# A change to a kernel

A Trainium2 kernel in raw Bass. Each change is traced through the code before it is run; then its result is given, and at the end why.

## The inputs

From the reference program:

~~~python
kernel_name = 'mk_gnn_preln_d4_gnn_r8_3bf275'
~~~

The reference program's inputs, by name, type and shape:

~~~text
x: float32 [6250, 64]
src: int32 [200000]
dst: int32 [200000]
edge_type_8: int32 [200000]
edge_weight: float32 [200000]
L0_gnn_w1: float32 [64, 64]
L0_gnn_b1: float32 [64]
L0_gnn_w2: float32 [64, 64]
L0_gnn_b2: float32 [64]
L1_gnn_W1: float32 [128, 64]
L1_gnn_b1: float32 [64]
L1_gnn_W2: float32 [64, 64]
L1_gnn_b2: float32 [64]
L2_gnn_W_self: float32 [64, 64]
L2_gnn_b_self: float32 [64]
L2_gnn_W_neigh: float32 [64, 64]
L2_gnn_b_neigh: float32 [64]
L3_gnn_basis1: float32 [4, 64, 64]
L3_gnn_comp1: float32 [8, 4]
L3_gnn_root1: float32 [64, 64]
L3_gnn_bias1: float32 [64]
L3_gnn_basis2: float32 [4, 64, 64]
L3_gnn_comp2: float32 [8, 4]
L3_gnn_root2: float32 [64, 64]
L3_gnn_bias2: float32 [64]
~~~

## The kernel

This version passes the check below. Parts that the changes do not touch are left out, as marked.

~~~python
import concourse.bass as bass
from concourse import mybir
from contextlib import ExitStack
N = 6250
E = 200000
D = 64
T = 8
NB = 4
P = 128
J = 50
NPAD = P * J
ST = 2
GH = 2
G = ST * GH
SH = P * GH
SC = ST * SH
K = 8
KD = 4
NI = -(-E // (SC * K))
NS = NI * K
EP = NS * SC
EH = EP // ST
NCH = NS * G
AW = D + T
JG = 10
NG = J // JG
# ... lines 27 to 31 left out
ROUND = 1.5 * 2.0 ** 23
# ... lines 33 to 37 left out
NGRP = -(-(NC + NPAD // WN) // P)
TP = NGRP * P
BS = P // WN
# ... lines 41 to 46 stand in the diff
               edge_w1, edge_b1, edge_w2, edge_b2,
               self_wT, self_b, neigh_wT, neigh_b,
               basis1, comp1, root1, bias1, basis2, comp2, root2, bias2, out):
    f32, f16, bf16, i32 = mybir.dt.float32, mybir.dt.float16, mybir.dt.bfloat16, mybir.dt.int32
    ALU = mybir.AluOpType
    ACT = mybir.ActivationFunctionType
    AX = mybir.AxisListType
    tab = nc.dram_tensor("node_table", [NPAD, D], f32).ap()
    ytab = nc.dram_tensor("typed_table", [NPAD * T, D], f32).ap()
    spread = nc.dram_tensor("spread_table", [EP + NPAD, AW], f32).ap()
    scans = nc.dram_tensor("scan_rows", [EP, D], f32).ap()
# ... lines 58 to 63 stand in the diff
            return ctx.enter_context(nc.sbuf_tensor(name, shape, dt))
        def sem(name):
            return ctx.enter_context(nc.semaphore(name))
        src_i = sb("src_i", [P, NCH + K * G], i32)
        srct_i = sb("srct_i", [P, NCH + K * G], i32)
        wgt_inv = sb("wgt_inv", [P, 2 * NCH])
        wgt_s, inv_s = wgt_inv[:, 0:NCH], wgt_inv[:, NCH:2 * NCH]
        keep0 = wgt_inv[:, 0:TP // 2].bitcast(bf16)
        hi_s = sb("hi_s", [P, NCH], f16)
        lo_s = sb("lo_s", [P, NCH], f16)
        xs = sb("xs", [P, J, D])
        hs = sb("hs", [P, J, D])
        ws = sb("ws", [P, J, D])
        big = sb("big", [P, 2 * J * D + J * AW])
# ... lines 78 to 91 left out
            return t[:, :, :].rearrange("p j d -> p (j d)")[:, n * w:n * w + w]
        dst_e, fa = part(es, 0), part(es, 1)
        fb, typ_e = part(rs, 0), part(rs, 1)
# ... lines 95 to 102 stand in the diff
        iota_r = sb("iota_r", [P, CW, HQ], f16)
        ones16 = sb("ones16", [P, 1], bf16)
        zeroes = sb("zeroes", [P, 1])
        nid = sb("nid", [P, J])
        typc = sb("typc", [P, 1])
        pair = sb("pair", [P, ST])
# ... lines 109 to 118 left out
        idx = sb("idx", [P, K, G], i32)
        gat = sb("gat", [P, K, GH, ST, D])
        flags = sb("flags", [P, 2, KD, SH], bf16)
        keep = flags[:, 0, :, :]
        typb = flags[:, 1, :, :]
# ... lines 124 to 129 stand in the diff
        row_k = sb("row_superchunk", [P, J])
        cross = sb("cross", [P, J])
        mid = sb("mid", [P, D])
        share = sb("share", [P, JG, D])
        crow = [sb(f"crow{n}", [P, P]) for n in range(2)]
        oh = sb("oh", [P, 2, HB // HQ, P, HQ], f16)
        ol = sb("ol", [P, 2, HB // HQ, CW, HQ], f16)
# ... lines 137 to 160 left out
        fil, fit, tpr, hsm, zed = (shared[:, a:a + c].rearrange("p (b n) -> p b n", b=2)
# ... lines 162 to 170 left out
        def bank(n, w=512):
            return ps[:, 512 * n:512 * n + w]
# ... lines 173 to 183 left out
        s_v = sem("vector_chain")
# ... lines 185 to 214 left out
        s_bbk = sem("block_scans_transposed_back")
        s_srw = sem("slot_rows_kept")
# ... lines 217 to 222 stand in the diff
        s_pre = sem("partition_prefix_summed")
        s_endi = sem("end_index_ready")
# ... lines 225 to 228 left out
        s_gat = [sem(f"rows_gathered{k}") for k in range(K)]
        s_scl = sem("rows_scaled")
        s_turn = sem("rows_transposed")
# ... lines 232 to 234 left out
        s_dump = [sem(f"scan_rows_dumped{h}") for h in range(KD // 2)]
        s_keep = [sem(f"keep_loaded{h}") for h in range(KD // 2)]
        s_axe = [sem(f"spread_rows_loaded{h}") for h in range(KD // 2)]
# ... lines 238 to 246 left out
        s_zed = sem("edge_mlp_rectified")
        s_wsum = sem("inverse_counts_summed")
        s_wev = sem("inverse_counts_kept")
# ... lines 250 to 266 left out
        MLP = 1
        PADDED = [s for s in range(NS - K, NS) if EH + s * SH >= E]
# ... lines 269 to 272 left out
        def nth(q):
            return q - 1
# ... lines 275 to 307 left out
        def since(eng, semaphore, value):
            if not isinstance(value, int) or value > 0:
                eng.wait_ge(semaphore, value)
        def steps(eng, count, per, body, lag=0, tail=0):
# ... lines 312 to 322 left out
        def eights(eng, body, lag=0, tail=0):
# ... lines 324 to 333 left out
            for n in range(lag):
                unit(NI, n, lambda m, n=n: m > n)
        def lagged(c, n, lag):
            return (c if n >= lag else c - 1), (n - lag) % K
        def flags_loaded(q, h, i):
            return 32 * (nth(q) * NI + (NI if q > MLP else 0) + i)
        def dense(eng, body, trail):
            def unit(g):
                body(g, lambda m: not isinstance(g, int) or g >= m, lambda m: not isinstance(g, int) or g + m < NGRP)
# ... lines 343 to 346 left out
            for g in range(NGRP - 2, NGRP):
                unit(g)
# ... lines 349 to 357 stand in the diff
        n_w = 2 * len(bd) + len(bias) + 2 + 6
        block = ctx.enter_context(nc.Block())
        @block.sync
        def _(sp):
            sp.dma_start(src_i[:, 0:NCH], src).then_inc(s_edge, 16)
            sp.dma_start(fst[:, :].bitcast(i32).unsqueeze(2),
# ... lines 364 to 377 left out
            sp.dma_start(keep0[0:AW, :], keep_d.rearrange("g u -> (g u)")[None, :].to_broadcast([AW, TP])).then_inc(s_kpl, 16)
            sp.wait_ge(s_zs, 1)
            for n, (w, b) in {"g1": (gcn_w1, gcn_b1), "g2": (gcn_w2, gcn_b2),
# ... lines 381 to 385 left out
                if b is not None:
                    sp.dma_start(bias[n][:, :], b[None, :].to_broadcast([P, D])).then_inc(s_w, 16)
            for h in range(ST):
                sp.dma_start(eb2[D * h:D * h + D, :], edge_b2[:, None]).then_inc(s_w, 16)
            for n, (ba, co) in enumerate(((basis1, comp1), (basis2, comp2))):
                for h in range(2):
                    sp.dma_start(bas[n][D * h:D * h + D, :, :], ba.rearrange("b i o -> i b o")).then_inc(s_w, 16)
                sp.dma_start(com[n][:, :, :], co[None, :, :].to_broadcast([P, T, NB])).then_inc(s_w, 16)
            for t in range(ST):
                for a in range(4):
                    n = 4 * t + a
# ... lines 397 to 402 stand in the diff
            sp.dma_start(ax, sums_d[0:NPAD, :].rearrange("(p j) d -> p j d", j=J)).then_inc(s_ax, 16)
            sp.dma_start(wgt_s, wgt).then_inc(s_wgt, 16)
            def table(q, rows):
                for g in range(NG):
                    c = slice(g * JG, g * JG + JG)
                    sp.wait_ge(s_tabrdy, (q - 1) * NG + g + 1)
                    sp.dma_start(tab.rearrange("(p j) d -> p j d", j=J)[:, c, :], rows[:, c, :]).then_inc(s_tab, 16)
            def typed_table(m):
                rows = ytab.rearrange("(p j t) d -> p j (t d)", j=J, t=T)
                for y in range(J // 5):
                    c = 5 * y + 5
                    sp.wait_ge(s_ya, m * J + c)
                    sp.dma_start(rows[:, 5 * y:c, :], ysl[:, y % 2, :, :]).then_inc(s_yd[y % 2], 16)
            def load_flags(s, h, n_rows, w):
                slots = keep8[:, KD * h:KD * h + KD, :] if n_rows == 1 else flags[:, :, 2 * h:2 * h + 2, :]
                for n in range(ST):
                    row = flags_d[0:n_rows, bass.ds(n * EH + s * SH, w * SH)][None, :, :].to_broadcast([D, n_rows, w * SH])
                    if n_rows == 1:
                        to = slots[D * n:D * n + D, :, :].rearrange("d k n -> d (k n)").unsqueeze(1)
                    else:
                        to = slots[D * n:D * n + D, :, :, :].rearrange("d r k n -> d r (k n)")
                    sp.dma_start(to, row).then_inc(s_keep[h], 16)
            def load_spread(s, h):
# ... lines 426 to 432 stand in the diff
                    if q == MLP:
                        load_flags(2 * h, h, 2, 2)
                        load_spread(2 * h, h)
                    else:
                        load_flags(KD * h, h, 1, KD)
                def within(s):
                    return not isinstance(s, int) or s < NS
                def step(s, c, n, live):
                    if q != MLP and n % KD == 0 and live(KD) and within(s + KD):
                        sp.wait_ge(s_scan, nth(q) * NS + s)
                        load_flags(s + KD, 1 - n // KD, 1, KD)
                    if q == MLP and n % 2 == 0 and within(s + KD):
                        sp.wait_ge(s_axc, s + 2)
                        load_spread(s + KD, n // 2 % 2)
# ... lines 447 to 452 stand in the diff
                sp.dma_start(mid[:, :], scans[MIDROW:MIDROW + 1, :].to_broadcast([P, D])).then_inc(s_mid, 16)
            table(1, ws)
            edge_pass(1)
            table(2, hs)
# ... lines 457 to 461 left out
            for g in range(NG):
                c = slice(g * JG, g * JG + JG)
                sp.wait_ge(s_fin, g + 1)
                sp.dma_start(out.rearrange("(p j) d -> p j d", j=J)[:, c, :], ws[0:N // J, c, :]).then_inc(s_out, 16)
            for h in range(KD // 2):
# ... lines 467 to 469 left out
        def _(pool):
            loose = {"allow_small_or_imprecise_dtypes": True}
# ... lines 472 to 477 stand in the diff
            nc.gpsimd.memset(ones16[:, :], 1.0)
            nc.gpsimd.memset(zeroes[:, :], 0.0)
            nc.gpsimd.memset(ones[:, :], 1.0).then_inc(s_iota, 1)
            nc.gpsimd.memset(ident[:, :], 0.0)
            nc.gpsimd.memset(lower[:, :], 0.0).then_inc(s_const, 1)
            pool.wait_ge(s_const, 1)
            nc.gpsimd.affine_select(out=ident[:, :], in_=ident[:, :], compare_op=ALU.not_equal, fill=1.0,
                                    base=0, pattern=[[-1, P]], channel_multiplier=1)
            nc.gpsimd.affine_select(out=lower[:, :], in_=lower[:, :], compare_op=ALU.is_ge, fill=1.0,
                                    base=0, pattern=[[-1, P]], channel_multiplier=1).then_inc(s_const, 1)
# ... lines 488 to 504 left out
            def sums(rows, result):
                w = D // 2
                while w:
                    to = ws[:, :, 0:w] if w > 1 else result.unsqueeze(2)
                    follow(nc.gpsimd.tensor_tensor(to, rows[:, :, 0:w], rows[:, :, w:2 * w], ALU.add))
                    rows, w = ws, w // 2
# ... lines 511 to 532 left out
            def gather_chunks(x):
                nc.gpsimd.indirect_dma_start(chk[:, :], None, ctab[:, :],
                                             bass.IndirectOffsetOnAxis(ap=chunk_i[:, x:x + 1], axis=0)).then_inc(s_chk, 16)
# ... lines 536 to 540 left out
            for b in range(2):
                pool.wait_ge(s_ctd[b], 16 * 2 * ST)
# ... lines 543 to 551 left out
            def edge_pass(q):
                table = tab if q < 3 else ytab
                if q < 3:
                    pool.wait_ge(s_tab, 16 * q * NG)
# ... lines 556 to 558 left out
                def step(s, c, k, live):
                    pool.wait_ge(s_idx, nth(q) * IDXF + s + 1)
                    since(pool, s_turn, nth(q) * NS + s - (K - 1))
                    pool.sem_inc(s_go_pool, 1)
# ... lines 563 to 568 stand in the diff
                eights(pool, step, tail=1)
                for h in range(KD // 2):
                    pool.wait_ge(s_dump[h], 32 * NI * q)
                if q == MLP:
                    pool.wait_ge(s_endi, 1)
                for j in range(J):
                    nc.gpsimd.indirect_dma_start(es[:, j, :], None, scans[:, :],
                                                 bass.IndirectOffsetOnAxis(ap=end_i[:, j:j + 1], axis=0)
                                                 ).then_inc(s_ends[j // JG], 16)
            pool.wait_ge(s_zero, 16 * zero_parts)
            for j in range(J):
                if j % JG == 0:
                    pool.wait_ge(s_sprd, j // JG + 1)
                nc.gpsimd.indirect_dma_start(spread[:, :], bass.IndirectOffsetOnAxis(ap=start_i[:, j:j + 1], axis=0),
# ... lines 583 to 586 left out
        def _(act):
# ... lines 588 to 599 left out
            def keep_transposed(name, g):
# ... lines 601 to 603 left out
                nc.scalar.copy(tsl[:, c % 2, :], wide(c % 2)).then_inc(s_lc, 1)
            def typed(m, g, some=range(JG)):
                for j in range(g * JG + some[0], g * JG + some[-1] + 1):
# ... lines 607 to 609 left out
                    nc.scalar.copy(ysl[:, y % 2, j % 5, :], bank(4 + j % 2)).then_inc(s_ya, 1)
            def group(g):
                return slice(g * JG, g * JG + JG)
            def edge_pass(q):
                lag = 3 if q == MLP else 1
                def step(s, c, n, live):
                    b, k = n % 2, n % KD
                    if q == MLP and live(0):
                        act.wait_ge(s_axe[k // 2], 16 * (c * 2 + n // KD + 1))
                        since(act, s_turn, nth(q) * NS + s - 1)
                        for to, first in ((axf, 0), (axl, T)):
                            last = nc.scalar.copy(to[:, b, :, :, :].rearrange("p g t d -> p t g d"),
                                                  axe[:, k, :, :, first:first + D])
                        last.then_inc(s_axc, 1)
                    if q == MLP and live(1):
                        act.wait_ge(s_hsum, s)
# ... lines 626 to 636 stand in the diff
                        act.wait_ge(s_back, nth(q) * NS + s - lag + 1)
                        since(act, s_dump[k1 // 2], 16 * (nth(q) * NI * 2 + c1 * 2 + n1 // KD))
                        nc.scalar.copy(dmp[:, k1, :, :, :],
                                       bank(2 + k1 % 2, G * D).rearrange("p (g t d) -> p t g d", g=GH, t=ST)
                                       ).then_inc(s_evac, 1)
                        if k1 % 2:
                            act.wait_ge(s_evac, nth(q) * NS + s - lag + 1)
                            act.dma_start(scans[bass.ds((s - lag - 1) * SC, 2 * SC), :].rearrange("(p r) d -> p (r d)", p=P),
# ... lines 645 to 648 left out
            for n in range(4 * ST):
                for g in range(GH):
                    m = GH * n + g
                    act.wait_ge(s_ctt, m + 1)
                    since(act, s_ctd[n % 2], 16 * (n // 2))
# ... lines 654 to 659 stand in the diff
                act.wait_ge(s_kt, g + 1)
                if live:
                    act.wait_ge(s_soh, 8 * g + 4 * h - 4)
                nc.scalar.copy(keys[:, :, h * BS:h * BS + BS],
                               bank(6, 3 * P).rearrange("p (f u) -> p f u", f=3)[:, :, h * BS:h * BS + BS]).then_inc(s_key, 1)
            def keep_slot_rows(b, h, live):
                act.wait_ge(s_bbk, b + 1)
                if live is not None:
                    act.wait_ge(s_slot[h], 16 * live)
                nc.scalar.copy(srw[:, h, :], bank(7, AW)).then_inc(s_srw, 1)
# ... lines 670 to 693 left out
            for t in range(NG + 2):
# ... lines 695 to 700 left out
                if t < NG:
                    act.wait_ge(s_le, PLAIN.index(("g1", t)) + 1)
                    nc.scalar.activation(hs[:, group(t), :], hs[:, group(t), :], ACT.Gelu).then_inc(s_go, 1)
# ... lines 704 to 733 left out
        def _(dve):
            v = nc.vector
            chained, roots = [0], [0]
            def link(ins):
                chained[0] += 1
                ins.then_inc(s_v, 1)
                dve.wait_ge(s_v, chained[0])
# ... lines 741 to 748 left out
            def rows(a, n=J):
# ... lines 750 to 771 left out
            def end_rows(q, g):
                c = group(g)
                dve.wait_ge(s_mid, 16 * q)
                link(v.tensor_tensor(share[:, :, :], rows(mid, JG), cols(cross[:, c], JG), ALU.mult))
                dve.wait_ge(s_ends[g], 16 * JG * q)
                link(v.tensor_tensor(es[:, c, :], es[:, c, :], share[:, :, :], ALU.max if q == MLP else ALU.add))
            def split(f, q, r):
                link(v.tensor_scalar(q, f, 1.0 / J, -(J - 1) / (2.0 * J), ALU.mult, ALU.add))
                link(v.tensor_scalar(q, q, ROUND, None, ALU.add))
                link(v.tensor_scalar(q, q, ROUND, None, ALU.subtract))
                link(v.scalar_tensor_tensor(out=r, in0=q, scalar=-float(J), in1=f, op0=ALU.mult, op1=ALU.add))
            dve.wait_ge(s_edge, 16)
            link(v.tensor_copy(fa, src_i[:, 0:NCH]))
# ... lines 785 to 790 stand in the diff
            dve.wait_ge(s_iota, 1)
            def onehots(to, ids, vals):
                n, w = vals.shape[0], ids.shape[1]
                return v.tensor_tensor(to, ids.unsqueeze(1).to_broadcast([n, HB // HQ, w, HQ]),
                                       vals.rearrange("p (q i) -> p q i", i=HQ).unsqueeze(2).to_broadcast([n, HB // HQ, w, HQ]),
                                       ALU.is_equal)
            def step_onehots(ahead):
                b = ahead
                link(v.tensor_scalar(fst_k[:, :], fst[:, :], -float(ahead), None, ALU.add))
                link(v.tensor_scalar(fst_g[:, 0:CK], fst_k[:, :], 1.0 / P, -(P - 1) / (2.0 * P), ALU.mult, ALU.add))
                link(v.tensor_scalar(fst_g[:, 0:CK], fst_g[:, 0:CK], ROUND, None, ALU.add))
                link(v.tensor_scalar(fst_g[:, 0:CK], fst_g[:, 0:CK], ROUND, None, ALU.subtract))
                link(v.scalar_tensor_tensor(out=fst_u[:, 0:CK], in0=fst_g[:, 0:CK], scalar=-float(P), in1=fst_k[:, :],
# ... lines 804 to 861 left out
            dve.wait_ge(s_ctt, GH * 4 * ST)
# ... lines 863 to 868 left out
            def fill_index(q):
                v.tensor_copy(idx[:, :, :].rearrange("p k g -> p (k g)"), idx_tab[q][:, 0:K * G]).then_inc(s_idx, K)
# ... lines 871 to 877 left out
            def typed_weights():
                for n in range(2):
# ... lines 880 to 883 left out
                    for h in range(2):
                        half = slice(D * h, D * h + D)
                        last = v.tensor_reduce(out=wz[n][half, h, :].rearrange("p (t o) -> p t o", t=T),
                                               in_=wprod[half, :, :, :].rearrange("p t b o -> p t o b"),
                                               axis=AX.X, op=ALU.add)
                    link(last)
            def mask_sources(g):
                dve.wait_ge(s_chk, 16 * (g + 1))
                since(dve, s_kt, g)
                v.scalar_tensor_tensor(out=klm[:, :], in0=chk[:, 0:CH], scalar=sc_w[:, bass.ds(g, 1)], in1=chk[:, CH:2 * CH],
                                       op0=ALU.is_equal, op1=ALU.mult).then_inc(s_klm, 1)
# ... lines 895 to 914 left out
            def group_of_steps(g, live, more):
                for n in range(8):
# ... lines 917 to 928 left out
                    if n % 4 == 2 and live(1):
                        scan_block(2 * g + h - 2, h, is_at(g, 1) and h == 0, live(2))
                    if n % 4 == 3 and (live(1) or h):
                        sum_terms(2 * g + h - 1, 1 - h, live(2) or live(1) and h)
            def last_blocks():
                scan_block(2 * NGRP - 2, 0, False, True)
# ... lines 935 to 942 stand in the diff
                    v.tensor_copy(fil[:, 1, SH - 1:SH], bank(6, 1))
                    link(v.tensor_copy(fit[:, 1, SH - 1:SH], ps[:, 512 * 6 + 1:512 * 6 + 2]))
                def step(s, c, n, live):
                    b = n % 2
# ... lines 947 to 952 stand in the diff
                                            scale[:, bass.ds(s * G, G)].unsqueeze(2).to_broadcast([P, G, D]),
                                            ALU.mult).then_inc(s_scl, 1)
                    if q == MLP and live(0):
                        dve.wait_ge(s_turn, nth(q) * NS + s + 1)
                        dve.wait_ge(s_keep[n // 2 % 2], flags_loaded(q, n // 2 % 2, c * 2 + n // KD + 1))
                        since(dve, s_fil, s)
                        v.tensor_tensor_scan(fil[:, b, :], keep[:, n % KD, :], bank(4 + b, SH),
                                             fil[:, 1 - b, SH - 1:SH], ALU.mult, ALU.add)
                        v.tensor_tensor_scan(fit[:, b, :], keep[:, n % KD, :], bank(4 + b)[:, SH:2 * SH],
                                             fit[:, 1 - b, SH - 1:SH], ALU.mult, ALU.add).then_inc(s_fil, 1)
                        dve.wait_ge(s_fil, s + 1)
                        since(dve, s_mlp, s - 1)
                        v.tensor_tensor(hsm[:, b, :], bank(b, SH), fil[:, b, :], ALU.add).then_inc(s_hsum, 1)
                        since(dve, s_wsum, s - 1)
                        v.scalar_tensor_tensor(out=tpr[:, b, :], in0=typb[:, n % KD, :], scalar=typc[:, 0:1],
                                               in1=fit[:, b, :], op0=ALU.is_equal, op1=ALU.mult
                                               ).then_inc(s_tpr, 1)
                    if live(1):
                        c1, n1 = lagged(c, n, 1)
                        if q == MLP:
                            dve.wait_ge(s_zed, s)
                            values, kept, op = zed[:, 1 - b, :], keep[:, n1 % KD, :], ALU.max
                        else:
                            dve.wait_ge(s_turn, nth(q) * NS + s)
                            dve.wait_ge(s_keep[n1 // KD], flags_loaded(q, n1 // KD, c1 + 1))
                            values, kept, op = bank(1 - b, SH), keep8[:, n1, :], ALU.add
                        since(dve, s_scan, nth(q) * NS + s - 1)
# ... lines 980 to 985 stand in the diff
            link(v.tensor_reduce(out=deg[:, :], in_=cnt[:, :, :], axis=AX.X, op=ALU.add))
            v.tensor_tensor_scan(csum[:, :], ones[:, :], deg[:, :], 0.0, ALU.mult, ALU.add).then_inc(s_tot, 1)
# ... lines 988 to 991 left out
            def whole(result, scale, step):
                link(v.tensor_scalar(result, result, scale, -(step - 1) / (2.0 * step), ALU.mult, ALU.add))
                link(v.tensor_scalar(result, result, ROUND, None, ALU.add))
                link(v.tensor_scalar(result, result, ROUND, None, ALU.subtract))
            def row_of(result, e):
                link(v.tensor_scalar(row_h[:, :], e, float(EH), None, ALU.is_ge))
                link(v.scalar_tensor_tensor(out=row_u[:, :], in0=row_h[:, :], scalar=-float(EH), in1=e,
# ... lines 999 to 1034 left out
            for t in range(NG + 2):
                if t < NG:
                    c = group(t)
                    v.tensor_tensor(ws[:, c, :], ax[:, c, 0:D], cols(gcnf[:, c], JG), ALU.mult).then_inc(s_lin, 1)
# ... lines 1039 to 1079 left out
            for t in range(NG + 1):
                if t > 0:
                    norm(group(t - 1)).then_inc(s_lin, 1)
                if t < NG:
                    c = group(t)
                    end_rows(2, t)
                    v.tensor_tensor(ws[:, c, :], es[:, c, :], cols(meanf[:, c], JG), ALU.mult).then_inc(s_lin, 1)
# ... lines 1087 to 1094 left out
            for t in range(NG):
# ... lines 1096 to 1099 left out
                v.tensor_scalar(hs[:, c, :], es[:, c, :], 0.0, None, ALU.max).then_inc(s_lin, 1)
# ... lines 1101 to 1106 left out
            for t in range(NG):
# ... lines 1108 to 1110 left out
                v.tensor_tensor(ws[:, c, :], es[:, c, :], xs[:, c, :], ALU.add).then_inc(s_fin, 1)
        @block.tensor
        def _(pe):
            pe.wait_ge(s_const, 2)
            for ahead in range(2):
                pe.wait_ge(s_foh, ahead + 1)
# ... lines 1117 to 1124 left out
            nc.tensor.transpose(bank(2)[0:NGRP, 2 * P:3 * P], mk[:, :], ident[:, :]).then_inc(s_stp, 1)
            pe.wait_ge(s_val, 1)
            for h in range(2):
                for n in range(WN):
                    last = nc.tensor.matmul(bank(3)[n * BS:n * BS + BS, h * NGRP:h * NGRP + NGRP],
                                            ident[:, h * BS:h * BS + BS], sc_t[:, :], start=True, stop=True)
            last.then_inc(s_sel, 1)
            def count_sources(s, i, k, live):
                b = k % 2
                pe.wait_ge(s_oh, s + 1)
                for c in range(HB):
                    last = nc.tensor.matmul(bank(0, J), oh[:, b, c // HQ, :, c % HQ], ol[:, b, c // HQ, 0:J, c % HQ],
                                            start=is_at(s, 0) and c == 0,
# ... lines 1138 to 1143 stand in the diff
                for g in range(GH):
                    m = GH * n + g
                    since(pe, s_cte, m - 3)
                    for f, rows in enumerate((f_win, f_src, f_col, f_typ)):
                        last = nc.tensor.transpose(bank(4 + m % 4)[0:NS // 4, f * P:f * P + P],
                                                   rows.rearrange("p (s g t) -> p g t s", g=GH, t=ST)
                                                   [:, g, t, a * (NS // 4):(a + 1) * (NS // 4)], ident[:, :])
                    last.then_inc(s_ctt, 1)
            def turn_keys(g, live):
# ... lines 1153 to 1155 left out
                for f, rows in enumerate((klm[:, :], chk[:, 2 * CH:3 * CH], chk[:, 3 * CH:4 * CH])):
# ... lines 1157 to 1168 left out
            def turn_sums(b, h):
                pe.wait_ge(s_sum, b + 1)
                nc.tensor.transpose(bank(4 + h)[0:AW, 2 * P:3 * P], slr[:, h, :], ident[:, :]).then_inc(s_fwd, 1)
            def turn_scans(b, h, live):
# ... lines 1173 to 1175 left out
                nc.tensor.transpose(bank(7, AW), slt[:, h, :],
                                    ident[0:AW, 0:AW]).then_inc(s_bbk, 1)
# ... lines 1178 to 1234 left out
            def typed(m, g):
                c = ORDER_T.index((f"y{m}", g))
                pe.wait_ge(s_lc, c + 1)
                for j in range(g * JG, g * JG + JG):
                    since(pe, s_ya, m * J + j - 1)
# ... lines 1240 to 1245 left out
            def edge_pass(q):
                mlp = q == MLP
                lag = 2 if mlp else 1
# ... lines 1249 to 1254 stand in the diff
                        if wgt_tab[q] is not None:
# ... lines 1256 to 1261 stand in the diff
                            since(pe, s_scan, nth(q) * NS + s - 1)
                        pe.sem_inc(s_go_pe, 1)
                        for g in range(GH):
                            last = nc.tensor.transpose(by_edge(bank(b, SH), g),
                                                       gat[:, k, g, :, :].rearrange("p t d -> p (t d)"), ident[:, :])
                        if mlp:
                            pe.wait_ge(s_axc, s + 1)
                            since(pe, s_tpr, s - 1)
                            pe.sem_inc(s_go_pe, 1)
                            for to, rows in ((bank(4 + b, SH), axf), (bank(4 + b)[:, SH:2 * SH], axl)):
                                for g in range(GH):
                                    last = nc.tensor.transpose(by_edge(to, g), rows[:, b, g, :, :].rearrange("p t d -> p (t d)"),
                                                               ident[:, :])
# ... lines 1275 to 1288 stand in the diff
                        b1 = (k - lag) % 2
                        pe.wait_ge(s_scan, nth(q) * NS + s - lag + 1)
                        since(pe, s_evac, nth(q) * NS + s - lag - 1)
                        pe.sem_inc(s_go_pe, 1)
                        for g in range(GH):
# ... lines 1294 to 1299 stand in the diff
            for t in range(NG + 2):
                if t < NG:
                    turn("g1", t, ws)
                if 0 <= t - 1 < NG:
                    turn("g2", t - 1, hs)
                if t < NG:
                    multiply("g1", t)
                if 0 <= t - 2 < NG:
                    turn("ab", t - 2, hs)
# ... lines 1309 to 1355 left out
    before = _np.concatenate([_np.full(1, -1, dst.dtype), dst[:-1]])
# ... lines 1357 to 1377 left out
~~~

## The check

Each version is built for the chip and then run in the instruction-level simulator with its race detector on. The run must end, and the outputs must be finite and agree with the reference within bounds. A version can fail by a data race, a semaphore race, a deadlock, NaN or inf, wrong values, a read of memory that it has not written, or a refusal by the build. The simulator fills memory that was never written with NaN and refuses most reads of bytes that still belong to an earlier tile.

## Change 1, to the kernel above

~~~diff
--- before.py
+++ after.py
@@ -41,6 +41,9 @@
 NF = 4
 CW = (J + T) * WN
 SLOTS = TP * WN
+JB = 5
+JA = J // JB
+BY_PRODUCT = {1: (1, 4, 6), 2: (0, 1, 2, 4, 5, 6), 3: (), 4: ()}
 MIDROW = (EH - SH * 2) * ST + (P - 1) * 2 * G + G + GH - 1
 def gnn_kernel(nc, x, src, dst, typ, wgt, dst_row, prev_row, typ_row,
                gcn_w1, gcn_b1, gcn_w2, gcn_b2,
@@ -58,6 +61,7 @@
     flags_d = nc.dram_tensor("keep_and_type_rows", [2, EP], bf16).ap()
     ctab = nc.dram_tensor("chunk_table", [NC, NF * CH], f32).ap()
     keep_d = nc.dram_tensor("step_keeps", [NGRP, P], bf16).ap()
+    group_d = nc.dram_tensor("node_group_rows", [NS, P], f16).ap()
     sums_d = nc.dram_tensor("slot_sums", [NPAD + SLOTS, AW], f32).ap()
     with ExitStack() as ctx:
         def sb(name, shape, dt=f32):
@@ -95,8 +99,16 @@
         row_d, row_p = part(ax, 0), part(ax, 1)
         f_win, f_src, f_col, f_typ, f_par = part(es, 0), part(rs, 0), part(ax, 0), part(rs, 1), part(ax, 1)
         x3w = J * 3 * D // 2
+        x3p = big[:, 0:x3w].bitcast(bf16).rearrange("p (n j d) -> p n j d", n=3, d=D)
+        masks = big[:, x3w:x3w + JA * P].bitcast(bf16).rearrange("p (b a e) -> p b a e", b=2, a=JA)
         x3 = big[:, 0:x3w].bitcast(bf16).rearrange("p (j n) -> p j n", j=J)
         aw = (J + T) * P // 2
+        grp = sb("node_groups", [P, NS])
+        nodes = sb("nodes_in_groups", [P, NS])
+        grp_id = sb("group_ids", [P, JA, P], f16)
+        node_id = sb("node_ids", [P, JB])
+        grows = sb("group_rows", [P, K, P], f16)
+        picked = sb("picked_nodes", [P, JB, D])
         ident = sb("ident", [P, P])
         lower = sb("lower", [P, P])
         iota_hi = sb("iota_hi", [P, P, HQ], f16)
@@ -124,6 +136,7 @@
         keep8 = flags[:, :, :, :].rearrange("p r k n -> p (r k) n")
         dmp = sb("dmp", [P, KD, ST, GH, D])
         scn = sb("scn", [P, 2, SH])
+        group_t = scn[:, :, :].rearrange("p b n -> p (b n)")[0:NS // 4, 0:2 * P].bitcast(f16)
         row_h = sb("row_half", [P, J])
         row_u = sb("row_edge", [P, J])
         row_q = sb("row_pair", [P, J])
@@ -217,6 +230,15 @@
         s_slot = [sem(f"slot_rows_scattered{h}") for h in range(2)]
         s_ax = sem("node_sums_loaded")
         s_wgt = sem("edge_weights_loaded")
+        s_grp = sem("node_groups_split")
+        s_grt = sem("node_groups_transposed_to_rows")
+        s_grk = sem("node_group_rows_kept")
+        s_grd = sem("node_group_rows_written")
+        s_grl = [sem(f"node_group_rows_loaded{h}") for h in range(2)]
+        s_x3p = sem("table_rows_split")
+        s_msk = sem("node_groups_masked")
+        s_pgt = sem("rows_multiplied")
+        s_pick = sem("rows_picked")
         s_tabrdy = sem("table_values_ready")
         s_tab = sem("table_written")
         s_tot = sem("partition_totals_ready")
@@ -349,9 +371,20 @@
             trail()
         def is_at(s, unit):
             return isinstance(s, int) and s == unit
+        def by_dma(q, n):
+            return G - (n in BY_PRODUCT[q]), (GH - (n in BY_PRODUCT[q])) * (NS - K + n in PADDED)
         def gathered(q, s, c, n):
-            left_out = GH if NS - K + n in PADDED else 0
-            return 16 * (G * (nth(q) * NI + c + 1) - left_out * (nth(q) + is_at(s, NS - K + n)))
+            done = sum(NI * by_dma(o, n)[0] - by_dma(o, n)[1] for o in range(1, q))
+            per, left_out = by_dma(q, n)
+            return 16 * (done + (c + 1) * per - left_out * is_at(s, NS - K + n))
+        def products_until(q, c, n):
+            done = NI * sum(len(BY_PRODUCT[o]) for o in range(1, q))
+            return done + c * len(BY_PRODUCT[q]) + sum(m < n for m in BY_PRODUCT[q])
+        def place(s, c, n, ahead):
+            c1, n1 = c + (n + ahead) // K, (n + ahead) % K
+            return s + ahead, c1, n1, not isinstance(s, int) or s + ahead < NS
+        def product_loads(q):
+            return NI * sum(len(BY_PRODUCT[o]) > 0 for o in range(1, q))
         zero_rows = EP + NPAD
         zero_per = zrow // AW * P
         zero_parts = -(-zero_rows // zero_per)
@@ -397,6 +430,8 @@
                     sp.wait_ge(s_cte, 2 * n + 2)
                     rows = ctab[(t * NS + a * (NS // 4)) * 2:(t * NS + (a + 1) * (NS // 4)) * 2, :]
                     sp.dma_start(rows.rearrange("(s u) n -> s (u n)", u=2), cst[0:NS // 4, n % 2, :]).then_inc(s_ctd[n % 2], 16)
+            sp.wait_ge(s_grk, 1)
+            sp.dma_start(group_d.rearrange("(a s) p -> s a p", a=4), group_t.rearrange("s (a p) -> s a p", a=4)).then_inc(s_grd, 16)
             sp.wait_ge(s_rowd, 32)
             for h in range(2):
                 sp.wait_ge(s_slot[h], 16 * NGRP)
@@ -426,7 +461,15 @@
                 sp.dma_start(axe[:, 2 * h:2 * h + 2, :, :, :].rearrange("p k t g d -> p (k t g d)"),
                              spread[bass.ds(s * SC, 2 * SC), :].rearrange("(p r) d -> p (r d)", p=P)
                              ).then_inc(s_axe[h], 16)
+            def load_groups(c, h):
+                rows = group_d[bass.ds(c * K + h * KD, KD), :].rearrange("k e -> (k e)")[None, :].to_broadcast([P, KD * P])
+                sp.dma_start(grows[:, KD * h:KD * h + KD, :].rearrange("p k e -> p (k e)"), rows).then_inc(s_grl[h], 16)
             def edge_pass(q):
+                if BY_PRODUCT[q]:
+                    sp.wait_ge(s_grd, 16)
+                    since(sp, s_msk, products_until(q, 0, 0))
+                    for h in range(2):
+                        load_groups(0, h)
                 if q == MLP:
                     sp.wait_ge(s_scat, 16 * J)
                 for h in range(2):
@@ -447,6 +490,9 @@
                     if q == MLP and n % 2 and within(s - 1 + KD):
                         sp.wait_ge(s_scan, nth(q) * NS + s + 1)
                         load_flags(s - 1 + KD, n // 2 % 2, 2, 2)
+                    if BY_PRODUCT[q] and n % KD == KD - 1 and (not isinstance(c, int) or c + 1 < NI):
+                        since(sp, s_msk, products_until(q, c, n + 1))
+                        load_groups(c + 1, n // KD)
                 eights(sp, step, 0, 1)
                 for h in range(2):
                     sp.wait_ge(s_dump[h], 32 * NI * q)
@@ -472,6 +518,8 @@
             nc.gpsimd.iota(iota_hi[:, :, :], [[1, P], [0, HQ]], base=1, channel_multiplier=0, **loose)
             nc.gpsimd.iota(iota_r[:, 0:J * WN, :], [[1, J * WN], [0, HQ]], base=0, channel_multiplier=0, **loose)
             nc.gpsimd.iota(iota_r[:, J * WN:CW, :], [[1, T * WN], [0, HQ]], base=0, channel_multiplier=0, **loose)
+            nc.gpsimd.iota(grp_id[:, :, :], [[1, JA], [0, P]], base=0, channel_multiplier=JA, **loose)
+            nc.gpsimd.iota(node_id[:, :], [[1, JB]], base=0, channel_multiplier=0, **loose)
             nc.gpsimd.iota(chunk_n[:, :], [[1, CK]], base=0, channel_multiplier=CK, **loose)
             nc.gpsimd.iota(step_n[:, :], [[P, NGRP]], base=0, channel_multiplier=1, **loose)
             nc.gpsimd.memset(share[:, :, :], 1.0)
@@ -563,6 +611,8 @@
                     for g in range(G):
                         if any(is_at(s, unit) for unit in PADDED) and g % ST == ST - 1:
                             continue
+                        if k in BY_PRODUCT[q] and g == G - 1:
+                            continue
                         nc.gpsimd.indirect_dma_start(gat[:, k, g // ST, g % ST, :], None, table[:, :],
                                                      bass.IndirectOffsetOnAxis(ap=idx[:, k, g:g + 1], axis=0)
                                                      ).then_inc(s_gat[k], 16)
@@ -626,11 +676,11 @@
                         nc.scalar.activation(hsm[:, 1 - b, :], hsm[:, 1 - b, :], ACT.Relu).then_inc(s_relu, 1)
                     if q == MLP and live(2):
                         act.wait_ge(s_mlp, s - 1)
+                        act.wait_ge(s_wsum, s - 1)
                         since(act, s_scan, nth(q) * NS + s - 3)
                         nc.scalar.activation(zed[:, b, :], bank(6, SH), ACT.Relu,
                                              bias=eb2[:, 0:1]).then_inc(s_zed, 1)
-                        act.wait_ge(s_wsum, s - 1)
-                        nc.scalar.copy(inv_s[:, bass.ds((s - 2) * G, G)], bank(7, G)).then_inc(s_wev, 1)
+                        nc.scalar.copy(inv_s[:, bass.ds((s - 2) * G, G)], bank(6)[:, SH:SH + G]).then_inc(s_wev, 1)
                     if live(lag):
                         c1, n1 = lagged(c, n, lag)
                         k1 = n1 % KD
@@ -654,6 +704,8 @@
                     nc.scalar.copy(cst[0:NS // 4, n % 2, :].rearrange("s (u f g e) -> s u f g e", u=2, f=NF, g=GH)[:, :, :, g, :],
                                    bank(4 + m % 4)[0:NS // 4, :].rearrange("s (f u e) -> s u f e", u=2, f=NF)
                                    ).then_inc(s_cte, 1)
+            act.wait_ge(s_grt, 1)
+            nc.scalar.copy(group_t, bank(1)[0:NS // 4, :]).then_inc(s_grk, 1)
             root()
             act.wait_ge(s_rowd, 32)
             def keep_keys(g, h, live):
@@ -785,6 +837,12 @@
             split(fa, fb, lo_s[:, :])
             link(v.tensor_scalar(f_src, fb, 1.0, None, ALU.add))
             link(v.tensor_copy(hi_s[:, :], f_src))
+            last_chunks = fa.rearrange("p (s g) -> p s g", g=G)[:, :, G - 1]
+            link(v.tensor_scalar(grp[:, :], last_chunks, 1.0 / JB, -(JB - 1) / (2.0 * JB), ALU.mult, ALU.add))
+            link(v.tensor_scalar(grp[:, :], grp[:, :], ROUND, None, ALU.add))
+            link(v.tensor_scalar(grp[:, :], grp[:, :], ROUND, None, ALU.subtract))
+            v.scalar_tensor_tensor(out=nodes[:, :], in0=grp[:, :], scalar=-float(JB), in1=last_chunks,
+                                   op0=ALU.mult, op1=ALU.add).then_inc(s_grp, 1)
             dve.wait_ge(s_row, 80)
             v.scalar_tensor_tensor(out=srct_i[:, 0:NCH], in0=fa, scalar=float(T), in1=typ_e.bitcast(i32),
                                    op0=ALU.mult, op1=ALU.add).then_inc(s_split, 1)
@@ -935,8 +993,43 @@
                 sum_terms(2 * NGRP - 1, 1, True)
                 scan_block(2 * NGRP - 1, 1, False, True)
             dense(dve, group_of_steps, last_blocks)
+            def split_table(q):
+                rows = ws if q == MLP else hs
+                since(dve, s_tab, 16 * NG * min(q, 2))
+                for n in range(3):
+                    last = v.tensor_copy(x3p[:, n, :, :], rows[:, :, :])
+                    if n < 2:
+                        link(last)
+                        link(v.tensor_tensor(hs[:, :, :], rows[:, :, :], x3p[:, n, :, :], ALU.subtract))
+                        rows = hs
+                last.then_inc(s_x3p, 1)
+            def mask_groups(q, s, c, n):
+                if n not in BY_PRODUCT[q]:
+                    return
+                h = n // KD
+                dve.wait_ge(s_grl[h], 16 * (product_loads(q) + c + 1))
+                dve.wait_ge(s_pgt, products_until(q, c, n - 1)) if n > 0 else since(dve, s_pgt, products_until(q, c, 0) - (K - 1 in BY_PRODUCT[q]))
+                v.tensor_tensor(masks[:, n % 2, :, :], grows[:, n, :].unsqueeze(1).to_broadcast([P, JA, P]),
+                                grp_id[:, :, :], ALU.is_equal).then_inc(s_msk, 1)
+            def pick_nodes(q, s, c, n):
+                if n not in BY_PRODUCT[q]:
+                    return
+                dve.wait_ge(s_pgt, products_until(q, c, n + 1))
+                since(dve, s_turn, nth(q) * NS + s - (K - 1))
+                link(v.scalar_tensor_tensor(out=picked[:, :, :], in0=node_id[:, :].unsqueeze(2).to_broadcast([P, JB, D]),
+                                            scalar=nodes[:, bass.ds(s, 1)],
+                                            in1=bank(7, JB * D).rearrange("p (b d) -> p b d", b=JB),
+                                            op0=ALU.is_equal, op1=ALU.mult))
+                v.tensor_reduce(out=gat[:, n, GH - 1, ST - 1, :], in_=picked[:, :, :].rearrange("p b d -> p d b"), axis=AX.X,
+                                op=ALU.add).then_inc(s_pick, 1)
             def edge_pass(q):
                 scale = wgt_tab[q]
+                if BY_PRODUCT[q]:
+                    split_table(q)
+                    for s in range(3):
+                        mask_groups(q, s, 0, s)
+                        if s == 0:
+                            pick_nodes(q, 0, 0, 0)
                 link(v.memset(scn[:, 1, SH - 1:SH], 0.0))
                 if q == MLP:
                     dve.wait_ge(s_crs, 1)
@@ -947,6 +1040,8 @@
                     if live(0):
                         dve.wait_ge(s_gat[n], gathered(q, s, c, n))
                         v.tensor_copy(idx[:, n, :], idx_tab[q][:, bass.ds((s + K) * G, G)]).then_inc(s_idx, 1)
+                        if n in BY_PRODUCT[q] and scale is not None:
+                            dve.wait_ge(s_pick, products_until(q, c, n + 1))
                         if scale is not None:
                             rows4 = gat[:, n, :, :, :].rearrange("p g t d -> p (g t) d")
                             v.tensor_tensor(rows4, rows4,
@@ -980,6 +1075,11 @@
                         since(dve, s_back, nth(q) * NS + s - 2)
                         v.tensor_tensor_scan(scn[:, 1 - b, :], kept, values,
                                              scn[:, b, SH - 1:SH], ALU.mult, op).then_inc(s_scan, 1)
+                    if live(0):
+                        for ahead, work in ((1, pick_nodes), (3, mask_groups)):
+                            s1, c1, n1, there = place(s, c, n, ahead)
+                            if there:
+                                work(q, s1, c1, n1)
                 eights(dve, step, 1, tail=1)
             dve.wait_ge(s_ax, 16)
             link(v.tensor_copy(cnt[:, :, :], ax[:, :, D:AW]))
@@ -1138,6 +1238,11 @@
                                             stop=is_at(s, NHB - 1) and c == HB - 1)
                 last.then_inc(s_hist, 1)
             steps(pe, NHB // 2, 2, count_sources, tail=1)
+            pe.wait_ge(s_grp, 1)
+            for a in range(4):
+                last = nc.tensor.transpose(bank(1)[0:NS // 4, a * P:a * P + P], grp[:, a * (NS // 4):(a + 1) * (NS // 4)],
+                                           ident[:, :])
+            last.then_inc(s_grt, 1)
             pe.wait_ge(s_fld, 1)
             for n in range(4 * ST):
                 t, a = n // 4, n % 4
@@ -1249,6 +1354,21 @@
                 scaled = sum(w is not None for w in wgt_tab[:q])
                 def by_edge(a, g):
                     return a.rearrange("d (p g) -> d g p", g=GH)[:, g, :]
+                def multiply_rows(s, c, n):
+                    if n not in BY_PRODUCT[q]:
+                        return
+                    pe.wait_ge(s_msk, products_until(q, c, n + 1))
+                    since(pe, s_pick, products_until(q, c, n))
+                    for a in range(JA):
+                        for t in range(3):
+                            last = nc.tensor.matmul(bank(7, JB * D), masks[:, n % 2, a, :],
+                                                    x3p[:, t, JB * a:JB * a + JB, :].rearrange("p j d -> p (j d)"),
+                                                    start=a == 0 and t == 0, stop=a == JA - 1 and t == 2)
+                    last.then_inc(s_pgt, 1)
+                if BY_PRODUCT[q]:
+                    pe.wait_ge(s_x3p, sum(len(BY_PRODUCT[o]) > 0 for o in range(1, q + 1)))
+                    for s in range(2):
+                        multiply_rows(s, 0, s)
                 def step(s, c, k, live):
                     b = k % 2
                     if live(0):
@@ -1256,6 +1376,8 @@
                             pe.wait_ge(s_scl, scaled * NS + s + 1)
                         else:
                             pe.wait_ge(s_gat[k], gathered(q, s, c, k))
+                            if k in BY_PRODUCT[q]:
+                                pe.wait_ge(s_pick, products_until(q, c, k + 1))
                         if mlp:
                             since(pe, s_hsum, s - 1)
                         else:
@@ -1275,14 +1397,13 @@
                         last.then_inc(s_turn, 1)
                     if mlp and live(1):
                         pe.wait_ge(s_relu, s)
-                        since(pe, s_zed, s - 1)
+                        since(pe, s_wev, s - 1)
                         pe.sem_inc(s_go_pe, 1)
                         nc.tensor.matmul(bank(6, SH), bd["w2"][:, :], hsm[:, 1 - b, :],
                                          start=True, stop=True).then_inc(s_mlp, 1)
                         pe.wait_ge(s_tpr, s)
-                        since(pe, s_wev, s - 1)
                         for g in range(GH):
-                            last = nc.tensor.matmul(bank(7)[:, ST * g:ST * g + ST], by_edge(tpr[:, 1 - b, :], g),
+                            last = nc.tensor.matmul(bank(6)[:, SH + ST * g:SH + ST * g + ST], by_edge(tpr[:, 1 - b, :], g),
                                                     pair[:, :], start=True, stop=True)
                         last.then_inc(s_wsum, 1)
                     if live(lag):
@@ -1294,6 +1415,10 @@
                             last = nc.tensor.transpose(bank(2 + b1)[:, g * P:g * P + P],
                                                        by_edge(scn[:, b1, :], g), ident[:, :])
                         last.then_inc(s_back, 1)
+                    if live(0):
+                        s1, c1, n1, there = place(s, c, k, 2)
+                        if there:
+                            multiply_rows(s1, c1, n1)
                 eights(pe, step, lag, tail=1)
             pe.wait_ge(s_tot, 1)
             nc.tensor.matmul(bank(6, 1), lower[:, :], csum[:, J - 1:J], start=True, stop=True).then_inc(s_pre, 1)
~~~

### Trace

1. Inventory of the diff.
- Constants JB=5, JA=10 and BY_PRODUCT; DRAM `group_d` [392,128] f16.
- Views `x3p` and `masks` in `big`; tiles `grp`, `nodes`, `grp_id`, `node_id`, `grows`, `picked`; `group_t` as a view of `scn`.
- Nine semaphore names (ten semaphores).
- `by_dma`, `gathered`, `products_until`, `place` and `product_loads`: count arithmetic.
- SP: writes `group_d`, loads `grows` halves, reloads per four steps.
- Pool: two iotas; the g=3 gather is skipped in product steps.
- ACT: `s_wsum` wait moved up, inverse counts read from bank 6 columns 256..259, `group_t` copied from bank 1.
- DVE: group split, `split_table`, `mask_groups`, `pick_nodes`, and calls to these in the prologue and in `step`.
- PE: `grp` transposes into bank 1, `multiply_rows` into bank 7, w2 and count products share bank 6.

2. Sizes. E=200000 gives NI=49, NS=392, EH=100352, so PADDED is [390, 391], that is n=6 and 7. For q=1, n=6, `by_dma` gives 3 per trip and 1 left out. Pool at s=390 skips g=1 and g=3, so 2 gathers run, and 3-1=2. For n=7 it is 4 and 2. The counts agree. After pass 1, `done` for n=6 is 49*3-1=146, which matches the gathers issued.

3. Views. `big` is 2*3200+3600=10000 words. x3w=4800, and `masks` takes 1280 words, ending at 6080: in bounds. `group_t` takes the first 256 words of `scn`, which is 512 f16 columns on 98 partitions, equal to `bank(1)[0:98,:]`. Shapes match. The total of SBUF cannot be formed; growth is about 9 KB.

4. Arithmetic of the product. Table row p*50+j with group row//5 equals p*10+j//5, and `grp_id` has `channel_multiplier=JA`, step 1 over a. Groups stay below 1280, exact in f16. `nodes` is row-5*group, 0..4, and `node_id` counts 0..4. The three bf16 parts of each value accumulate in one group of 30 matmuls: start on the first, stop on the last, 320 columns, one bank. Values would be right if the orders hold.

5. Bank 6 sharing. Does `start=True` of the count product spoil w2's output? The PSUM page of the Trainium skill states that `first_mm` clears bits and not data, and nothing accumulates later into columns 0..255. ACT now waits `s_mlp` and then `s_wsum` before either read, and PE waits `since(pe, s_wev, s - 1)` before writing again. At s=5 PE needs wev 4, given by ACT step 5 (index 3), which needs wsum 4 from PE step 4. No cycle, no overlap of PE and ACT in bank 6.

6. Deadlock over products, q=2 start. DVE does mask 0, pick 0, mask 1, mask 2. PE does product 0 (needs `s_msk` 1), then product 1 (needs msk 2 and pick 1). Pick 0 needs `s_pgt` 1. Mask 2 needs `products_until(2,0,1)`=1 more product. All are met in turn. Middle trip: DVE at step s picks s+1, whose product PE issued at the end of step s-1, whose mask DVE wrote at step s-2. PE's step s-1 needs nothing from DVE beyond step s-1. This closes.

7. Mask buffer reuse. n=6 uses buffer 0 after n=4: it waits `products_until(q,c,5)`, covering n=4. n=0 of the next trip waits all of the former trip, covering n=6. `grows` half 0 is reloaded at n=3 after `products_until(q,c,4)` masks. `group_t` is read out before `s_grd`, SP waits that before `load_groups`, and DVE waits `s_grl` before scans overwrite `scn`. These close.

8. `gat` slot reuse. `pick_nodes` waits `s_turn` at nth*392+s-7, which covers turn s-8 of the same slot. The scaler waits `s_pick`; unscaled passes make PE wait it. Pool writes other columns of the slot. Ordered.

9. Now the two DVE instructions inside `pick_nodes`. The first writes `picked` through `link(...)`, and the second, `v.tensor_reduce(... in_=picked ...)`, reads it. The only order is link's: `chained[0] += 1`, `ins.then_inc(s_v, 1)`, `dve.wait_ge(s_v, chained[0])`. Is that count right when `pick_nodes` is called from `step`?

10. `step` runs under `eights(dve, step, 1, tail=1)`. The loop helper's lines are left out. The printed code nevertheless treats s as possibly symbolic: `isinstance(s, int)` in `is_at`, `within` and `place`, `bass.ds(s * G, G)` in the scale read, and `since`, which accepts a value that is not an int. So middle trips are one traced body that the machine repeats. In that body `chained[0]` is a Python number, fixed at trace time.

11. By hand for q=1, BY_PRODUCT (1,4,6). Let `s_v` be V when the repeated body is entered and `chained[0]` be V too. The body traces three links, waiting V+1, V+2 and V+3. First repetition: the increments bring V+1, V+2, V+3 in order, each wait meeting its own writer. Second repetition: `s_v` is already V+3. The write for n=1 will raise it to V+4, but its wait is still for V+1 and passes at once. The `tensor_reduce` is then issued with no completed wait on the write to `picked`. The same holds for n=4 and n=6 and for every later repetition.

12. Does some other wait stand between them? The two `wait_ge`/`since` calls of `pick_nodes`, on `s_pgt` and `s_turn`, precede the write. Nothing between write and reduce names a semaphore of the write other than `s_v`. Could program order on DVE serve? The VectorE page of the Trainium skill says the drain does not make a same-engine read after write safe, and describes stale reads with no semaphore. So 320 columns of `picked` are read without order.

13. Contrast in the printed step body: the old fil-to-hsm dependency uses `then_inc(s_fil, 1)` and `dve.wait_ge(s_fil, s + 1)`, a wait that moves with s. No older printed line in this step calls `link`. Lines 741 to 748 are left out, but the printed `link` already ends its chain with the static wait. Whether some left-out part adjusts `chained` around loops is not shown.

14. Aftermath. The repeated body leaves `s_v` ahead of `chained[0]` by three for each extra repetition, so every later `link`, such as those in `end_rows` and pass 2's `split_table`, also waits for a number already passed. Those dependent pairs lose their order too. No deadlock follows, since waits pass early.

15. Remaining new operands. `scalar_tensor_tensor` has one PSUM input, bank 7, which is allowed. The mask compare has two SBUF inputs from partition 0. bf16 matmul operands with fp32 PSUM output are legal. Whether bank 1 and `hs` are free at the new uses depends partly on left-out lines.

16. Weighing. Counts, shapes and the cross-engine protocol hold. The static `link` inside the repeated step leaves the write and read of `picked` unordered from the second repetition in pass 1, on every schedule if the body is a runtime loop. The forecast is a data race on `picked` reported by the race detector, ahead of any wrong value.

Verdict before the run: it fails with a data race (chance of passing: 20 in 100).

### Result

The version failed with a data race.

~~~text
RaceCondition: Single-core race (core 0)
READ(picked_nodes) without proper synchronization with prior op WRITE(picked_nodes) which is DVE instruction #1778, but this READ is only synchronized with DVE instructions through #1775.
Prior Instruction I-6215 : DVE TensorScalarPtr out=[dt.float32@picked_nodes_set:[[320, 128], [1, 320]]] in=[dt.float32@node_ids_set:[[5, 128], [1, 5], [0, 64]], dt.float32@nodes_in_groups_set:R[DVE_tmp_6218][[392, 128], [1, 1]], dt.float32@ps_set+3584:[[4096, 128], [1, 320]]] op0=AluOpType.is_equal reverse0=False op1=AluOpType.mult reverse1=False apply_transpose=False is_tensor_scalar_addr=False is_scalar_tensor_tensor=True is_tensor_tensor_scan=False negate_second_output=False  update:S[vector_chain]++1
Current Instruction I-6221 : DVE TensorReduce wait:S[vector_chain]>=151 out=[dt.float32@gat_set+448:[[2048, 128], [1, 64]]] in=[dt.float32@picked_nodes_set:[[320, 128], [1, 64], [64, 5]]] op=AluOpType.add axis=AxisListType.X  update:S[rows_picked]++1
~~~

## Trying a fix

Step 11 found it: I-6221 reads picked_nodes behind vector_chain>=151, a fixed count that earlier repetitions passed, so write #1778 is uncovered and order reaches only #1775. The repair needs a wait that moves with c; a semaphore of its own also keeps vector_chain equal to chained[0] afterwards.

~~~diff
--- before.py
+++ after.py
@@ -240,4 +240,5 @@
         s_pgt = sem("rows_multiplied")
         s_pick = sem("rows_picked")
+        s_pkm = sem("picked_nodes_masked")
         s_tabrdy = sem("table_values_ready")
         s_tab = sem("table_written")
@@ -1017,8 +1018,9 @@
                 dve.wait_ge(s_pgt, products_until(q, c, n + 1))
                 since(dve, s_turn, nth(q) * NS + s - (K - 1))
-                link(v.scalar_tensor_tensor(out=picked[:, :, :], in0=node_id[:, :].unsqueeze(2).to_broadcast([P, JB, D]),
-                                            scalar=nodes[:, bass.ds(s, 1)],
-                                            in1=bank(7, JB * D).rearrange("p (b d) -> p b d", b=JB),
-                                            op0=ALU.is_equal, op1=ALU.mult))
+                v.scalar_tensor_tensor(out=picked[:, :, :], in0=node_id[:, :].unsqueeze(2).to_broadcast([P, JB, D]),
+                                       scalar=nodes[:, bass.ds(s, 1)],
+                                       in1=bank(7, JB * D).rearrange("p (b d) -> p b d", b=JB),
+                                       op0=ALU.is_equal, op1=ALU.mult).then_inc(s_pkm, 1)
+                dve.wait_ge(s_pkm, products_until(q, c, n + 1))
                 v.tensor_reduce(out=gat[:, n, GH - 1, ST - 1, :], in_=picked[:, :, :].rearrange("p b d -> p d b"), axis=AX.X,
                                 op=ALU.add).then_inc(s_pick, 1)
~~~

Each pick raises s_pkm once, and products_until(q, c, n + 1) counts exactly the picks up to it, across passes too, so every tensor_reduce waits for its own write. The next write follows the last read through s_pick and s_pgt. The patch takes one more semaphore from a total that the left-out lines hide. The larger risk is a fault hidden behind this one, such as the reuse of bank 7 or x3p at pass 2. A pass is somewhat likelier than not. Chance of passing: 66 in 100.

The patched version passed the check.

The pass confirms that a wait rising with the trip orders the `picked` write before its reduce; the patched version was not run on a chip. The patch cures the fault and gives up one semaphore but no part of the change. Raising `s_pick` twice per pick, with its waits recounted, would also serve. That `vector_chain` now stays equal to `chained[0]` likely holds, but rests also on left-out `link` calls.

## Why change 1 failed

The rule that decides comes from the code: in a body that repeats at run time, a wait for something that each repetition does anew must move with the trip, unless the semaphore is set back between repetitions. Before the change the printed step body called no `link`; its own dependent pair, `fil` to `hsm`, was protected by `dve.wait_ge(s_fil, s + 1)`.

A chip is exposed too: the Trainium skill's VectorE page says DRAIN does not make a same-engine read after write safe, and no op stands between the two. How much of this strided read would be stale is not run.

The trace in hindsight. Steps 9 to 11 decided it and hold. Step 10 inferred a runtime loop while lines of `eights` were left out; the register operand `R[DVE_tmp_6218]` in the message bears that out. Which repetition failed is not printed. Step 12 looked at the read after the write only; one reduce is ordered before the next write of `picked` by PE's wait on `s_pick` before each product and DVE's wait on `s_pgt`, and the patched version added no wait for that pair. Step 14's later stale `link` waits are not shown by the message, and the patched version no longer calls `link` in `pick_nodes`.

To carry over. When a helper whose wait value is a trace-time counter is called from a loop body that repeats at run time, check whether that value advances with the trip or the semaphore is set back. If neither holds and nothing else orders the pair, a dependent pair on VectorE loses its order from the second repetition.
